# A change to a kernel

A Trainium2 kernel in raw Bass. Each change is traced through the code before it is run; then its result is given, and at the end why.

## The inputs

From the reference program:

~~~python
kernel_name = 'mk_decoder_preln_d1_seqx_r8_a13c59'
~~~

The reference program's inputs, by name, type and shape:

~~~text
x: float32 [4, 256, 256]
itok_BxS_13_99985: int32 [4, 256]
ctx_2048: float32 [4, 256, 256]
L0_attn_wq_codes: float32 [256, 2048]
L0_attn_wq_scales: float32 [8, 2048]
L0_attn_bq: float32 [2048]
L0_attn_wk_codes: float32 [256, 2048]
L0_attn_wk_scales: float32 [8, 2048]
L0_attn_bk: float32 [2048]
L0_attn_wv_codes: float32 [256, 2048]
L0_attn_wv_scales: float32 [8, 2048]
L0_attn_bv: float32 [2048]
L0_attn_wo_codes: float32 [2048, 256]
L0_attn_wo_scales: float32 [64, 256]
L0_attn_bo: float32 [256]
L0_ffn_router_w: float32 [32, 256]
L0_ffn_bias: float32 [32]
L0_ffn_w_gate: float32 [32, 256, 128]
L0_ffn_w_up: float32 [32, 256, 128]
L0_ffn_w_down: float32 [32, 128, 256]
L0_ffn_sw_gate: float32 [256, 128]
L0_ffn_sw_up: float32 [256, 128]
L0_ffn_sw_down: float32 [128, 256]
~~~

## The kernel

This version passes the check below. Parts that the changes do not touch are left out, as marked.

~~~python
from contextlib import ExitStack
import concourse.bass as bass
from concourse import mybir
F32 = mybir.dt.float32
F32R = mybir.dt.float32r
F16 = mybir.dt.float16
BF16 = mybir.dt.bfloat16
U32 = mybir.dt.uint32
I32 = mybir.dt.int32
ALU = mybir.AluOpType
ACT = mybir.ActivationFunctionType
AX = mybir.AxisListType
P = 128
T = 1024
D = 256
NT = T // P
KT = D // P
B, S = 4, 256
H, HD = 16, 128
FEAT = H * HD
QB = 32
G = H // 2
PAIRS = 2 * B
SCALE = float(HD) ** -0.5
EPS = 1e-5
NROUTE = 4
VOCAB = 12500
HALF = 512
NH = T // HALF
NE, TOPK, FI = 32, 4, 128
SLOTS = 128
# ... lines 32 to 39 stand in the diff
H0, VC, H1, WC = 0, 1, 2, 3
def wait(eng, sem, value):
    if isinstance(value, int) and value <= 0:
        return
    eng.wait_ge(sem, value)
def apart(eng):
    eng.nop(nofuse=True)
# ... lines 47 to 59 left out
PREP_SLOTS = {1: H0, 5: VC, 6: H1, 7: WC}
# ... lines 61 to 63 left out
class Plan:
    def __init__(self, g):
        self.g = g
        self.first = isinstance(g, int) and g == 0
        self.last = isinstance(g, int) and g == G - 1
        self.slots = slot_tiles(self.first, self.last)
        n = 0
        self.tiles = []
# ... lines 72 to 88 left out
        kind, m, hp, half = t
        at = {(Q, 0): 0, (K, 0): 1, (Q, 1): 2, (K, 1): 3}[(m, half)] + 1
# ... lines 91 to 113 left out
    def w_tile_number(self, b):
        for s, t, number, pos, place in self.tiles:
            if t[0] == "w" and t[3] == b and s < PAIRS:
# ... lines 117 to 123 stand in the diff
    body(Plan(0))
    with eng.Fori(1, G - 1) as g:
        body(Plan(g))
    body(Plan(G - 1))
def decoder_layer(nc, a, out):
    ctx = ExitStack()
    with ctx:
        def sb(name, shape, dt=F32):
            return ctx.enter_context(nc.sbuf_tensor(name, shape, dt))
        def sem(name):
            return ctx.enter_context(nc.semaphore(name))
        bank = [ctx.enter_context(nc.psum_tensor(f"bank{n}", [P, HALF], F32)) for n in range(8)]
        bS, bP, bO, bJ = bank[0:2], bank[2:4], bank[4:6], bank[6:8]
# ... lines 137 to 142 stand in the diff
        bo_b = sb("bo_b", [P, D])
        b_rows = sb("b_rows", [3 * H, HD])
        b_col = sb("b_col", [P, 3 * H])
        rw_rows = sb("rw_rows", [NE, D])
        rwT = sb("rwT", [P, KT, NE])
        rb = sb("rb", [P, NE])
        sgu = sb("sgu", [P, KT, 2, FI])
        sdn = sb("sdn", [P, D])
        iota_t = sb("iota_t", [P, TILES], F16)
        powers = sb("powers", [1, TILES // PACK, PACK])
        iota_f = sb("iota_f", [NE, NT])
        before = sb("before", [P, P], BF16)
        upto = sb("upto", [NE, NE], BF16)
        ones = sb("ones", [P, P], BF16)
# ... lines 157 to 165 left out
        oT_hi = sb("oT_hi", [P, 2, T], F32R)
# ... lines 167 to 175 stand in the diff
        rinv = sb("rinv", [P, 2, 2])
# ... lines 177 to 179 left out
        sd = sb("sd", [P, NT])
# ... lines 181 to 187 stand in the diff
        hidT = sb("hidT", [P, 2, SLOTS])
# ... lines 189 to 193 left out
        mask = sb("mask", [P, NROUTE, T])
        arena_end = nc.sbuf_base
        cursor = [arena_at]
        def later(name, shape, dt=F32):
            n = {F32: 4, I32: 4, U32: 4, F16: 2, BF16: 2}[dt]
            for m in shape[1:]:
                n *= m
            t = nc.alloc_sbuf_tensor_at(name, shape, dt, offset=cursor[0])
            cursor[0] += -(-n // 32) * 32
            assert cursor[0] <= arena_end
            return t
# ... lines 205 to 221 left out
        tiles_b = later("tiles_b", [NE, P], BF16)
        end_e = later("end_e", [NE, 1])
# ... lines 224 to 229 stand in the diff
        slot_i = later("slot_i", [P, TOPK, NT], I32)
# ... lines 231 to 237 stand in the diff
        source = later("source", [P, TILES], I32)
        src = later("src", [P, STEPS], I32)
        cursor[0] = many_at
# ... lines 241 to 248 stand in the diff
        gu_lo = pT_lo[:, :, :, :].rearrange("p a q k -> p a (q k)")
        zeros = sb("zeros", [1, P], BF16)
        d_x = [sem(f"d_x{half}") for half in range(2)]
        d_b, d_bo, d_ids, d_cw = sem("d_b"), sem("d_bo"), sem("d_ids"), sem("d_cw")
        d_w = [sem(f"d_w{c}") for c in range(4)]
        d_out = sem("d_out")
        p_const = sem("p_const")
        p_mask = sem("p_mask")
# ... lines 257 to 269 left out
        t_o, a_o, v_o = sem("t_o"), sem("a_o"), sem("v_o")
# ... lines 271 to 273 left out
        v_w = sem("v_w")
# ... lines 275 to 279 left out
        d_r, d_sw, d_h = sem("d_r"), sem("d_sw"), sem("d_h")
        d_m = sem("d_m")
        t_rw, v_rw = sem("t_rw"), sem("v_rw")
        a_hf, v_hf = sem("a_hf"), sem("v_hf")
        t_r, a_r, v_r = sem("t_r"), sem("a_r"), sem("v_r")
        t_gu, a_s, v_h = sem("t_gu"), sem("a_s"), sem("v_h")
        t_hT, a_hT, t_dn = sem("t_hT"), sem("a_hT"), sem("t_dn")
        v_sh, a_y = sem("v_sh"), sem("a_y")
# ... lines 288 to 293 stand in the diff
        bX, bG, bH, bY = bank[0:2], bank[2:4], bank[4:6], bank[6:8]
        SH = NT
        h_dram = nc.dram_tensor("h_dram", (T, D), F32, kind="Internal").ap()
        y_dram = nc.dram_tensor("y_dram", (TILES * SLOTS, D), F32, kind="Internal").ap()
        x_rows = a["x"].rearrange("b s d -> (b s) d").rearrange("(t p) d -> p t d", p=P)
        out_rows = out.rearrange("b s d -> (b s) d").rearrange("(t p) d -> p t d", p=P)
# ... lines 300 to 311 stand in the diff
                                      spread(scales[m][kt * 4:kt * 4 + 4, bass.ds(col, HD)])).then_inc(d_w[c], 16)
            elif c == VC:
                col = g * (2 * HD)
                dst_c = st_c[c][:, :, :].rearrange("p (t n) e -> p t (n e)", t=KT)
                dst_s = st_s[c][:, :, :].rearrange("p (t n) e -> p t (n e)", t=KT)
                eng.dma_start(dst_c, codes[V][:, :, bass.ds(col, 2 * HD)]).then_inc(d_w[c], 16)
                for kt in range(KT):
                    eng.dma_start(dst_s[:, kt, :],
                                  spread(scales[V][kt * 4:kt * 4 + 4, bass.ds(col, 2 * HD)])).then_inc(d_w[c], 16)
            else:
                dst_c = st_c[c][:, :, :].rearrange("p (h n) e -> p h (n e)", h=2)
                dst_s = st_s[c][:, :, :].rearrange("p (h n) e -> p h (n e)", h=2)
                eng.dma_start(dst_c, wo_codes[:, bass.ds(g * 2, 2), :]).then_inc(d_w[c], 16)
                for hp in range(2):
                    eng.dma_start(dst_s[:, hp, :],
                                  spread(a["wo_scales"][bass.ds(g * 8 + hp * 4, 4), :])).then_inc(d_w[c], 16)
        DMAS = {H0: 6, VC: 3, H1: 6, WC: 3}
        HT = NT // 2
# ... lines 330 to 333 left out
        def routed(n):
            return n // (NROUTE * KT), n // KT % NROUTE, n % KT
# ... lines 336 to 348 stand in the diff
                for c in chunks:
                    sp.wait_ge(p_wl, g * 4 + 3 + {H0: 1, VC: 2, H1: 3, WC: 4}[c])
                    load_chunk(sp, c, g + (1 if c == WC else 2))
            reload(0, (H0, VC, H1, WC))
            with sp.Fori(1, G - 2) as g:
                reload(g, (H0, VC, H1, WC))
            reload(G - 2, (WC,))
            sp.wait_ge(v_w, 4 * G + 1)
            EB = NE // 4
            for q in range(4):
                es = slice(q * EB, (q + 1) * EB)
                gate = a["w_gate"][es, :, :].rearrange("e (t p) i -> p e t i", p=P)
                up = a["w_up"][es, :, :].rearrange("e (t p) i -> p e t i", p=P)
                down = a["w_down"][es, :, :].rearrange("e p d -> p e d")
                gu = moe_w[:, es, 0:2 * D].rearrange("p e (t m) -> p e t m", t=KT)
                for t in range(KT):
                    sp.dma_start(gu[:, :, t, 0:FI], gate[:, :, t, :]).then_inc(d_m, 16)
                    sp.dma_start(gu[:, :, t, FI:2 * FI], up[:, :, t, :]).then_inc(d_m, 16)
                sp.dma_start(moe_w[:, es, 2 * D:EW], down).then_inc(d_m, 16)
            for half in range(2):
                ts = slice(half * HT, (half + 1) * HT)
                sp.wait_ge(v_ln, (4 + half + 1) * LN_STEPS)
                sp.dma_start(h_dram.rearrange("(t p) d -> p t d", p=P)[:, ts, :], h_row[:, ts, :]).then_inc(d_h, 16)
            for u in range(STEPS):
                sp.sem_inc(d_y[u], 16)
            def store(it):
                for u in range(STEPS):
                    sp.wait_ge(a_y, it * STEPS + u + 1)
                    sp.dma_start(y_dram[bass.ds((it * STEPS + u) * SLOTS, SLOTS), :], ysb[:, u, :]).then_inc(d_y[u], 16)
# ... lines 378 to 384 stand in the diff
        def _(pool):
            def prep(c, wm, load_count, free=None):
                wait(pool, d_w[c], load_count)
                pool.tensor_tensor(st_c[c][:, :, :], st_c[c][:, :, :], st_s[c][:, :, :], ALU.mult).then_inc(p_wm, 1)
                wait(pool, p_wm, wm)
                wait(pool, a_wh, wm)
                pool.tensor_tensor(w_lo[c][:, :, :], st_c[c][:, :, :], w_hi[c][:, :, :], ALU.subtract).then_inc(p_wl, 1)
            pool.memset(ident[:, :], 0.0).then_inc(p_const, 1)
            pool.memset(zeros[:, :], 0.0).then_inc(p_const, 1)
# ... lines 394 to 431 stand in the diff
                half, e, ft = routed(n)
                pool.wait_ge(a_z, n + 1)
                pool.tensor_tensor(gact[:, n % 4, :], gact[:, n % 4, :], mask[:, e, half * HALF:(half + 1) * HALF],
                                   ALU.mult).then_inc(p_gm, 1)
# ... lines 436 to 446 left out
            def gathers(it, first):
                for u in range(STEPS):
                    index = source[:, u:u + 1]
                    if not first:
                        wait(pool, t_x, (it - 1) * STEPS + (u + PACK if u % PACK == 0 else u + 1))
                        if u % PACK == 0:
                            pool.tensor_copy(src[:, u:u + PACK], source[:, bass.ds(it * STEPS + u, PACK)]).then_inc(p_src, 1)
                            wait(pool, p_src, (it - 1) * (STEPS // PACK) + u // PACK + 1)
                        apart(pool)
                        index = src[:, u:u + 1]
# ... lines 457 to 470 stand in the diff
            tiles = range(half * HT, (half + 1) * HT)
            hs = slice(half * HT, (half + 1) * HT)
            def statistics():
                for t in tiles:
                    dve.bn_stats(bn[:, t, :], src[:, t, :]).then_inc(v_ln, 1)
            def variances():
                for i, t in enumerate(tiles):
                    dve.wait_ge(v_ln, base + i + 1)
                    dve.bn_aggr(mv[:, t, :], bn[:, t, :]).then_inc(v_ln, 1)
                dve.wait_ge(v_ln, base + 2 * HT)
                dve.tensor_scalar(var[:, hs], mv[:, hs, 1], EPS, None, ALU.add).then_inc(v_ln, 1)
            def reciprocals():
                dve.wait_ge(a_sd, 2 * n + half + 1)
                k = base + 2 * HT + 1
                dve.reciprocal(rstd[:, hs], sd[:, hs]).then_inc(v_ln, 1)
                dve.wait_ge(v_ln, k + 1)
                dve.tensor_tensor(nt1[:, hs], rstd[:, hs], rstd[:, hs], ALU.mult).then_inc(v_ln, 1)
                dve.wait_ge(v_ln, k + 2)
                dve.tensor_tensor(nt1[:, hs], nt1[:, hs], var[:, hs], ALU.mult).then_inc(v_ln, 1)
                dve.wait_ge(v_ln, k + 3)
                dve.tensor_scalar(nt1[:, hs], nt1[:, hs], -0.5, 1.5, ALU.mult, ALU.add).then_inc(v_ln, 1)
                dve.wait_ge(v_ln, k + 4)
                dve.tensor_tensor(rstd[:, hs], rstd[:, hs], nt1[:, hs], ALU.mult).then_inc(v_ln, 1)
                dve.wait_ge(v_ln, k + 5)
            def rows():
                for t in tiles:
                    dve.tensor_scalar(h_row[:, t, :], src[:, t, :], mv[:, t, 0:1], rstd[:, t:t + 1],
                                      ALU.subtract, ALU.mult).then_inc(v_ln, 1)
            return statistics, variances, reciprocals, rows
        def ln_scalar(act, n, half):
            act.wait_ge(v_ln, (2 * n + half) * LN_STEPS + 2 * HT + 1)
            hs = slice(half * HT, (half + 1) * HT)
            act.activation(sd[:, hs], var[:, hs], ACT.Sqrt).then_inc(a_sd, 1)
        def ln_tensor(pe, n, half, banks):
            for kt in range(KT):
                for i in range(HT):
                    t = half * HT + i
                    pe.wait_ge(v_ln, (2 * n + half + 1) * LN_STEPS - HT + i + 1)
                    mm = pe.transpose(banks[kt][:, i * P:i * P + P], h_row[:, t, kt * P:kt * P + P], ident[:, :])
                mm.then_inc(t_ln, 1)
        def ln_high(act, n, half, banks):
            for kt in range(KT):
                act.wait_ge(t_ln, 4 * n + 2 * half + kt + 1)
                act.copy(hT_hi[:, kt, half * HALF:(half + 1) * HALF], banks[kt][:, :]).then_inc(a_ln, 1)
        def ln_low(dve, n, half, banks):
            sl = slice(half * HALF, (half + 1) * HALF)
            for kt in range(KT):
                dve.wait_ge(a_ln, 4 * n + 2 * half + kt + 1)
                dve.tensor_tensor(hT_lo[:, kt, sl], banks[kt][:, :], hT_hi[:, kt, sl], ALU.subtract).then_inc(v_lnlo, 1)
        FIRST = [bank[2:4], bank[4:6]]
        @block.tensor
        def _(pe):
# ... lines 523 to 525 left out
                return pe.matmul(o, l_hi, r_hi, start=False, stop=stop, skip_group_check=share)
# ... lines 527 to 540 stand in the diff
                if pl is not None:
                    which, value = pl.freed(pos)
                    wait(pe, {"qk": v_qk, "v": v_v, "w": v_w, "ctx": v_c}[which], value)
                elif pos >= 2:
                    wait(pe, v_qk, pos - 1)
# ... lines 546 to 602 left out
            def attend(pl, i):
# ... lines 604 to 609 left out
                for kt in range(2):
                    mm = mm3(bO[i % 2][:, 0:S], v_hi[:, 2 * b + kt, hp, :], v_lo[:, 2 * b + kt, hp, :],
# ... lines 612 to 617 stand in the diff
                for i in range(PAIRS + (DRAIN + 1 if pl.last else 0)):
# ... lines 619 to 640 left out
            def post(n):
                half, e, ft = routed(n)
                pe.wait_ge(v_g, n + 1)
                for j in range(4):
                    yb = ENDS[half][j // 2][:, (j % 2) * D:(j % 2) * D + D]
# ... lines 646 to 656 stand in the diff
                    zero(0 if n == 1 else 1)
# ... lines 658 to 660 left out
                    post(n - BEHIND)
# ... lines 662 to 674 stand in the diff
                gate_up(n, None, lambda kt: hT_f[:, kt, n * P:(n + 1) * P])
# ... lines 676 to 720 left out
            for t in range(NT):
                mm = pe.matmul(bank[1][0:NE, 0:1], member[:, t, :], ones[:, 0:1], start=t == 0, stop=t == NT - 1)
            mm.then_inc(t_r, 1)
# ... lines 724 to 726 left out
            pe.matmul(bank[2][0:NE, 0:1], upto[:, :], tiles_b[:, 0:1], start=True, stop=True)
# ... lines 728 to 755 stand in the diff
                        row_turn(j + 1, 0, it + 1)
# ... lines 757 to 763 stand in the diff
                        hidden_turn(u - 1 + STEPS)
# ... lines 765 to 800 stand in the diff
                src = bJ[pos % 2]
# ... lines 802 to 815 left out
                apart(act)
# ... lines 817 to 823 stand in the diff
                        p = pl.pair(i)
                        wait(act, v_max, p + 1)
                        wait(act, t_pT, p - 3 if not (pl.first and i < 4) else 0)
                        for qt in range(2):
                            ex = act.activation(prob[:, i % 4, qt, :], bS[i % 2][:, qt * S:(qt + 1) * S], ACT.Exp,
                                                bias=nmax[:, i % 2, qt:qt + 1], scale=SCALE,
# ... lines 830 to 838 left out
                    if not (pl.first and i < ATTEND) and i < PAIRS + ATTEND:
# ... lines 840 to 846 left out
                        act.activation(oT_hi[:, hp, b * S:(b + 1) * S], bO[j % 2][:, 0:S], ACT.Identity,
# ... lines 848 to 855 stand in the diff
                            kind = {VC: "v", H1: "qk", WC: "w"}[c]
                            wait(act, t_j, [tile[2] for tile in pl.tiles if tile[1][0] == kind and tile[0] < PAIRS][-1] + 1)
# ... lines 858 to 903 left out
            def trip(it, first, last):
                for u in range(STEPS + (2 if last else 0)):
                    j = it * STEPS + u
                    if u < STEPS:
                        silu(u, j + SH)
                    if not (first and u < 1) and u < STEPS + 1:
                        hidden_copy(u - 1 + STEPS, j - 1 + SH)
                    if not (first and u < 2):
                        wait(act, t_dn, j - 1 + SH)
                        s = (u - 2) % STEPS
                        if not first:
                            wait(act, d_y[s], (it + 1 if u >= 2 else it) * 16)
                        act.copy(ysb[:, s, :], bY[u % 2][:, 0:D]).then_inc(a_y, 1)
            trip(0, True, False)
            with act.Fori(1, TRIPS - 1) as it:
                trip(it, False, False)
# ... lines 920 to 935 stand in the diff
                src = bJ[pos % 2]
# ... lines 937 to 951 left out
                else:
                    wait(dve, a_qk, pos + 1 if pl is None else pl.qk_count(t))
                    g_h = 0 if pl is None else (pl.g + (1 if kind == "next" else 0)) * 2 + hp
                    dve.scalar_tensor_tensor(out=qk_lo[:, hp, m, n * HALF:(n + 1) * HALF], in0=src[:, :],
                                             scalar=b_col[:, bass.ds(g_h + m * H, 1)],
# ... lines 957 to 962 stand in the diff
                    if i < PAIRS:
# ... lines 964 to 988 left out
                    if not (pl.first and i < ATTEND) and i < PAIRS + ATTEND:
# ... lines 990 to 993 left out
                        dve.scalar_tensor_tensor(out=oT_lo[:, hp, b * S:(b + 1) * S], in0=bO[j % 2][:, 0:S],
                                                 scalar=b_col[:, bass.ds(head, 1)], in1=oT_hi[:, hp, b * S:(b + 1) * S],
                                                 op0=ALU.add, op1=ALU.subtract).then_inc(v_o, 1)
                    if pl.last and i == PAIRS + 2:
                        dve.wait_ge(v_w, 4 * G - 1)
                        for part in ln_vector(dve, 1, 0, x_acc):
                            part()
# ... lines 1001 to 1011 stand in the diff
            def add_routed(half):
# ... lines 1013 to 1038 left out
            def add_shared(t):
                dve.wait_ge(t_dn, t + 1)
                dve.tensor_tensor(x_acc[:, t, :], bY[t % 2][:, 0:D], x_acc[:, t, :], ALU.add).then_inc(v_sh, 1)
# ... lines 1042 to 1071 left out
            dve.tensor_tensor(member[:, :, :].rearrange("p t e -> p e t"), two[:, :, 0, :], two[:, :, 1, :],
                              ALU.add).then_inc(v_r, 1)
# ... lines 1074 to 1096 stand in the diff
            with nc.allow_low_precision(reason="integers under 2 ** 20"):
                dve.tensor_reduce(packed[:, :], expert[:, :].rearrange("p (w i) -> p w i", i=PACK), AX.X, ALU.add).then_inc(v_r, 1)
# ... lines 1099 to 1109 left out
            own(dve.tensor_tensor(in_tile[:, :, :], iota_tc[:, :, :], part_h[:, 0, :].unsqueeze(1).to_broadcast([P, TILES, CH]),
                                  ALU.is_equal))
# ... lines 1112 to 1117 stand in the diff
            own(dve.tensor_reduce(gain[:, :, :], work[:, :, :, :].rearrange("p e k t -> p k t e"), AX.X, ALU.add))
            own(dve.tensor_reduce(gsum[:, :], gain[:, :, :].rearrange("p k t -> p t k"), AX.X, ALU.add))
# ... lines 1120 to 1126 left out
            def trip(it, last):
                for u in range(STEPS):
                    j = it * STEPS + u
                    if u < STEPS - 1 or not last:
                        row_copy(j + 1, u + 1)
                    product(u, j + SH)
            row_copy(0, 0)
# ... lines 1134 to 1148 stand in the diff
        **{n: f"L0_ffn_{n}" for n in ("router_w", "bias", "w_gate", "w_up", "w_down",
                                      "sw_gate", "sw_up", "sw_down")}}
# ... lines 1151 to 1165 left out
~~~

## The check

Each version is built for the chip and then run in the instruction-level simulator with its race detector on. The run must end, and the outputs must be finite and agree with the reference within bounds. A version can fail by a data race, a semaphore race, a deadlock, NaN or inf, wrong values, a read of memory that it has not written, or a refusal by the build. The simulator fills memory that was never written with NaN and refuses most reads of bytes that still belong to an earlier tile.

## Change 1, to the kernel above

~~~diff
--- before.py
+++ after.py
@@ -32,8 +32,9 @@
 TILES = (T * TOPK + NE * (SLOTS - 1)) // SLOTS + 1
 STEPS = 8
 TRIPS = TILES // STEPS
+LAST = 2
 PACK = 4
-assert TRIPS * STEPS == TILES == 64
+assert TRIPS * STEPS == TILES == 64 and STEPS == 2 * PACK
 CH = TOPK * NT
 EW = 3 * D
 Q, K, V, W = 0, 1, 2, 3
@@ -117,7 +118,7 @@
                 return number
     def weights(self, chunk, ahead):
         if ahead == 0 and self.first and chunk != WC:
-            return {H0: 1, VC: 2, H1: 3}[chunk]
+            return {H0: 1, H1: 2, VC: 3}[chunk]
         base = self.g * 4 + 3 if (ahead or chunk == WC) else (self.g - 1) * 4 + 3
         return base + {H0: 1, VC: 2, H1: 3, WC: 4}[chunk] - (3 if (self.last and chunk == WC and not ahead) else 0)
 def over_groups(eng, body):
@@ -137,6 +138,7 @@
         Z_BANKS = bank[2:6]
         ENDS = [bank[0:2], bank[6:8]]
         ident = sb("ident", [P, P])
+        yg_at = [nc.sbuf_base]
         x_in = sb("x_in", [P, NT, D])
         h_row = sb("h_row", [P, NT, D])
         x_acc = sb("x_acc", [P, NT, D])
@@ -167,9 +169,11 @@
         oT_lo = sb("oT_lo", [P, 2, T], F32R)
         moe_w = nc.alloc_sbuf_tensor_at("moe_w", [P, NE, EW], F32, offset=moe_at)
         assert nc.sbuf_base >= moe_at + NE * EW * 4
+        yg_at.append(nc.sbuf_base)
         prob = sb("prob", [P, 4, 2, S])
         pT_hi = sb("pT_hi", [P, 2, 2, S], F32R)
         pT_lo = sb("pT_lo", [P, 2, 2, S], F32R)
+        yg = [nc.alloc_sbuf_tensor_at(f"yg{n}", [P, 2, NT, D], F32, offset=at) for n, at in enumerate(yg_at)]
         rmax = sb("rmax", [P, 2, 2])
         nmax = sb("nmax", [P, 2, 2])
         rsum = sb("rsum", [P, 2, 2])
@@ -181,7 +185,9 @@
         rstd = sb("rstd", [P, NT])
         nt1 = sb("nt1", [P, NT])
         ids = sb("ids", [P, T], I32)
+        xg_at = nc.sbuf_base
         cw = sb("cw", [P, NROUTE, KT, D])
+        xg_last = nc.alloc_sbuf_tensor_at("xg_last", [P, LAST * STEPS, D], F32, offset=xg_at)
         hT_f = cw[:, :, :, :].rearrange("p (k a) t d -> p k (a t d)", k=KT)
         sg = sb("sg", [P, 2, FI])
         hid = sb("hid", [P, 2, FI])
@@ -224,6 +230,7 @@
         past = later("past", [NE, TILES], BF16)
         expert = later("expert", [1, TILES])
         packed = later("packed", [1, TILES // PACK], I32)
+        used = later("used", [1, 1], I32)
         base = later("base", [P, NE])
         place = later("place", [P, NE, NT])
         slot_f = later("slot_f", [P, TOPK, NT])
@@ -231,7 +238,6 @@
         part_i = later("part_i", [P, 2, CH], I32)
         part_h = later("part_h", [P, 2, CH], F16)
         in_tile = later("in_tile", [P, TILES, CH], F16)
-        in_slot_at = cursor[0]
         in_slot = later("in_slot", [P, SLOTS, CH], F16)
         gain = later("gain", [P, TOPK, NT])
         gsum = later("gsum", [P, NT])
@@ -241,8 +247,6 @@
         xT = later("xT", [P, 2, D])
         xg = later("xg", [P, STEPS, D])
         ysb = later("ysb", [P, STEPS, D])
-        cursor[0] = in_slot_at
-        yg = later("yg", [P, NT, D])
         gact = x_in[:, :, :].rearrange("p (a t) d -> p a (t d)", a=4)
         gm = prob[:, :, :, :].rearrange("p a q k -> p a (q k)")
         gu_hi = pT_hi[:, :, :, :].rearrange("p a q k -> p a (q k)")
@@ -288,6 +292,7 @@
         t_x, v_x = sem("t_x"), sem("v_x")
         d_g = [sem(f"d_g{u}") for u in range(STEPS)]
         d_y = [sem(f"d_y{u}") for u in range(STEPS)]
+        d_gl = [sem(f"d_gl{n}") for n in range(LAST * STEPS)]
         d_yg = [sem(f"d_yg{t}") for t in range(NT)]
         v_own = sem("v_own")
         p_src, v_cmb = sem("p_src"), sem("v_cmb")
@@ -300,12 +305,13 @@
         codes = [a[f"w{n}_codes"].rearrange("(t p) n -> p t n", p=P) for n in "qkv"]
         scales = [a[f"w{n}_scales"] for n in "qkv"]
         wo_codes = a["wo_codes"].rearrange("(h p) n -> p h n", p=P)
-        def load_chunk(eng, c, g):
+        def load_chunk(eng, c, g, parts=(Q, K)):
             def spread(rows):
                 return rows.unsqueeze(1).to_broadcast([rows.shape[0], QB, rows.shape[1]])
             if c in (H0, H1):
                 col = g * (2 * HD) + (0 if c == H0 else HD)
-                for j, m in enumerate((Q, K)):
+                for m in parts:
+                    j = (Q, K).index(m)
                     eng.dma_start(st_c[c][:, KT * j:KT * j + KT, :], codes[m][:, :, bass.ds(col, HD)]).then_inc(d_w[c], 16)
                     for kt in range(KT):
                         eng.dma_start(st_s[c][:, KT * j + kt, :],
@@ -336,13 +342,17 @@
         block = ctx.enter_context(nc.Block())
         @block.sync
         def _(sp):
-            for half in range(2):
+            def load_x(eng, half):
                 ts = slice(half * HT, (half + 1) * HT)
-                sp.dma_start(x_in[:, ts, :], x_rows[:, ts, :]).then_inc(d_x[half], 16)
-            for c in (H0, VC, H1):
-                load_chunk(sp, c, 0)
+                eng.dma_start(x_in[:, ts, :], x_rows[:, ts, :]).then_inc(d_x[half], 16)
+            load_x(sp, 0)
+            load_chunk(sp, H0, 0, (Q,))
+            load_x(sp, 1)
+            load_chunk(sp, H1, 0)
+            load_chunk(sp, VC, 0)
             load_chunk(sp, WC, 0)
-            for c, n in ((H0, 1), (VC, 2), (H1, 3)):
+            sp.dma_start(bo_b[:, :], a["bo"].unsqueeze(0).to_broadcast([P, D])).then_inc(d_bo, 16)
+            for c, n in ((H0, 1), (H1, 2), (VC, 3)):
                 sp.wait_ge(p_wl, n)
                 load_chunk(sp, c, 1)
             def reload(g, chunks):
@@ -378,7 +388,7 @@
             with sp.Fori(0, TRIPS) as it:
                 store(it)
             for t in range(0, NT, 2):
-                sp.wait_ge(v_cmb, (TOPK - 1) * NT + t + 2)
+                sp.wait_ge(v_cmb, (t + 2) * TOPK)
                 sp.dma_start(out_rows[:, t:t + 2, :], x_acc[:, t:t + 2, :]).then_inc(d_out, 16)
             sp.wait_ge(d_out, 16 * (NT // 2))
         @block.gpsimd
@@ -394,38 +404,47 @@
             pool.wait_ge(p_const, 2)
             pool.affine_select(out=ident[:, :], in_=ident[:, :], compare_op=ALU.not_equal, fill=1.0,
                                base=0, pattern=[[-1, P]], channel_multiplier=1).then_inc(p_const, 1)
-            for n, c in enumerate((H0, VC, H1)):
+            for n, c in enumerate((H0, H1, VC)):
                 prep(c, n + 1, 16 * DMAS[c])
-            for half in range(2):
-                pool.wait_ge(d_x[half], 16)
-            pool.wait_ge(d_bo, 16)
-            pool.tensor_tensor(x_acc[:, :, :], x_in[:, :, :],
-                               bo_b[:, :].unsqueeze(1).to_broadcast([P, NT, D]), ALU.add).then_inc(v_w, 1)
-            pool.wait_ge(d_ids, 16)
-            per = VOCAB // NROUTE
-            for e in range(NROUTE):
-                pool.tensor_scalar(mask[:, e, :], ids[:, :], float(per * e) if e else float(per), None,
-                                   ALU.is_ge if e else ALU.is_lt).then_inc(p_mask, 1)
-            pool.wait_ge(p_mask, NROUTE)
-            for e in range(1, NROUTE - 1):
-                pool.tensor_tensor(mask[:, e, :], mask[:, e, :], mask[:, e + 1, :], ALU.subtract).then_inc(p_mask, 1)
-            pool.iota(iota_t[:, :], pattern=[[1, TILES]], base=0, channel_multiplier=0,
-                      allow_small_or_imprecise_dtypes=True).then_inc(p_const, 1)
-            pool.iota(iota_f[:, :], pattern=[[SLOTS, NT]], base=0, channel_multiplier=0,
-                      allow_small_or_imprecise_dtypes=True).then_inc(p_const, 1)
-            pool.memset(ones[:, :], 1.0).then_inc(p_const, 1)
-            for i in range(PACK):
-                pool.memset(powers[:, :, i:i + 1], float(NE ** i)).then_inc(p_const, 1)
-            pool.wait_ge(p_const, 6 + PACK)
-            pool.affine_select(out=before[:, :], in_=ones[:, :], compare_op=ALU.is_gt, fill=0.0,
-                               base=0, pattern=[[1, P]], channel_multiplier=-1).then_inc(p_const, 1)
-            pool.affine_select(out=upto[:, :], in_=ones[0:NE, 0:NE], compare_op=ALU.is_ge, fill=0.0,
-                               base=0, pattern=[[1, NE]], channel_multiplier=-1).then_inc(p_const, 1)
+            def add_bias():
+                for half in range(2):
+                    pool.wait_ge(d_x[half], 16)
+                pool.wait_ge(d_bo, 16)
+                pool.tensor_tensor(x_acc[:, :, :], x_in[:, :, :],
+                                   bo_b[:, :].unsqueeze(1).to_broadcast([P, NT, D]), ALU.add).then_inc(v_w, 1)
+            def masks():
+                pool.wait_ge(d_ids, 16)
+                per = VOCAB // NROUTE
+                for e in range(NROUTE):
+                    pool.tensor_scalar(mask[:, e, :], ids[:, :], float(per * e) if e else float(per), None,
+                                       ALU.is_ge if e else ALU.is_lt).then_inc(p_mask, 1)
+                pool.wait_ge(p_mask, NROUTE)
+                for e in range(1, NROUTE - 1):
+                    pool.tensor_tensor(mask[:, e, :], mask[:, e, :], mask[:, e + 1, :], ALU.subtract).then_inc(p_mask, 1)
+            def constants():
+                pool.iota(iota_t[:, :], pattern=[[1, TILES]], base=0, channel_multiplier=0,
+                          allow_small_or_imprecise_dtypes=True).then_inc(p_const, 1)
+                pool.iota(iota_f[:, :], pattern=[[SLOTS, NT]], base=0, channel_multiplier=0,
+                          allow_small_or_imprecise_dtypes=True).then_inc(p_const, 1)
+                pool.memset(ones[:, :], 1.0).then_inc(p_const, 1)
+                for i in range(PACK):
+                    pool.memset(powers[:, :, i:i + 1], float(NE ** i)).then_inc(p_const, 1)
+                pool.wait_ge(p_const, 6 + PACK)
+                pool.affine_select(out=before[:, :], in_=ones[:, :], compare_op=ALU.is_gt, fill=0.0,
+                                   base=0, pattern=[[1, P]], channel_multiplier=-1).then_inc(p_const, 1)
+                pool.affine_select(out=upto[:, :], in_=ones[0:NE, 0:NE], compare_op=ALU.is_ge, fill=0.0,
+                                   base=0, pattern=[[1, NE]], channel_multiplier=-1).then_inc(p_const, 1)
             def body(pl):
                 g = pl.g
+                if pl.last:
+                    masks()
                 for c in ((WC,) if pl.last else (H0, VC, H1, WC)):
                     ahead = 0 if c == WC else 1
                     prep(c, pl.weights(c, ahead), (g + ahead) * (16 * DMAS[c]) + 16 * DMAS[c])
+                    if pl.first and c == H0:
+                        add_bias()
+                    if pl.first and c == WC:
+                        constants()
             over_groups(pool, body)
             pool.wait_ge(p_mask, 2 * NROUTE - 2)
             for n in range(RSTEPS):
@@ -457,14 +476,20 @@
                     pool.indirect_dma_start(out=xg[:, u, :], out_offset=None, in_=h_dram,
                                             in_offset=bass.IndirectOffsetOnAxis(ap=index, axis=0)).then_inc(d_g[u], 16)
             gathers(0, True)
-            with pool.Fori(1, TRIPS) as it:
+            with pool.Fori(1, TRIPS - LAST) as it:
                 gathers(it, False)
+            pool.wait_ge(t_gu, SH)
+            for n in range(LAST * STEPS):
+                index = source[:, (TRIPS - LAST) * STEPS + n:(TRIPS - LAST) * STEPS + n + 1]
+                pool.indirect_dma_start(out=xg_last[:, n, :], out_offset=None, in_=h_dram,
+                                        in_offset=bass.IndirectOffsetOnAxis(ap=index, axis=0)).then_inc(d_gl[n], 16)
+            tiles = pool.value_load(used[0:1, 0:1], min_val=1, max_val=TILES)
             for u in range(STEPS):
-                pool.wait_ge(d_y[u], 16 * TRIPS + 16)
-            for k in range(TOPK):
-                for t in range(NT):
-                    wait(pool, v_cmb, (k - 1) * NT + t + 1)
-                    pool.indirect_dma_start(out=yg[:, t, :], out_offset=None, in_=y_dram,
+                pool.wait_ge(d_y[u], (tiles + (STEPS - 1 - u)) // STEPS * 16 + 16)
+            apart(pool)
+            for t in range(NT):
+                for k in range(TOPK):
+                    pool.indirect_dma_start(out=yg[k // 2][:, k % 2, t, :], out_offset=None, in_=y_dram,
                                             in_offset=bass.IndirectOffsetOnAxis(ap=slot_i[:, k, t:t + 1], axis=0)).then_inc(d_yg[t], 16)
         def ln_vector(dve, n, half, src):
             base = (2 * n + half) * LN_STEPS
@@ -527,14 +552,8 @@
             pe.wait_ge(p_const, 3)
             pe.wait_ge(d_b, 16 * 3)
             pe.transpose(bJ[0][:, 0:3 * H], b_rows[:, :], ident[0:3 * H, 0:3 * H]).then_inc(t_b, 1)
-            pe.wait_ge(d_r, 32)
-            for kt in range(KT):
-                mm = pe.transpose(bJ[1][:, kt * NE:(kt + 1) * NE], rw_rows[:, kt * P:(kt + 1) * P], ident[0:NE, 0:NE])
-            mm.then_inc(t_rw, 1)
-            for half in range(2):
-                ln_tensor(pe, 0, half, FIRST[half])
+            ln_tensor(pe, 0, 0, FIRST[0])
             pe.wait_ge(v_b, 1)
-            pe.wait_ge(v_rw, 1)
             def proj_tile(pl, tile, number, pos, final=False):
                 kind, m, hp, n = tile
                 o = bJ[pos % 2]
@@ -612,6 +631,8 @@
                              pT_hi[:, i % 2, kt, :], pT_lo[:, i % 2, kt, :], kt == 0, kt == 1)
                 mm.then_inc(t_o, 1)
             for pos, t in enumerate(PRO_TILES):
+                if pos == 2:
+                    ln_tensor(pe, 0, 1, FIRST[1])
                 pe.wait_ge(v_lnlo, 2 + 2 * t[3])
                 proj_tile(None, t, pos, pos)
             def body(pl):
@@ -646,11 +667,18 @@
                     mm = mm3(yb, gu_hi[:, n % 2, j * P:(j + 1) * P], gu_lo[:, n % 2, j * P:(j + 1) * P],
                              cT_hi[:, e, ft, :], cT_lo[:, e, ft, :], False, e == NROUTE - 1 and ft == KT - 1, True)
                 mm.then_inc(t_y, 1)
+            pe.wait_ge(d_r, 32)
+            pe.wait_ge(v_o, G * PAIRS)
+            for kt in range(KT):
+                mm = pe.transpose(bank[5][:, kt * NE:(kt + 1) * NE], rw_rows[:, kt * P:(kt + 1) * P], ident[0:NE, 0:NE])
+            mm.then_inc(t_rw, 1)
             pe.wait_ge(v_c, NROUTE)
             ln_tensor(pe, 1, 0, ENDS[0])
             for n in range(RSTEPS + BEHIND):
                 if n % (RSTEPS // 2) == 0 and n < RSTEPS:
                     pe.wait_ge(v_lnlo, 6 if n == 0 else 8)
+                if n == 3:
+                    pe.wait_ge(v_rw, 1)
                 if n < RSTEPS:
                     pre(n)
                 if n in (1, RSTEPS // 2 + 1):
@@ -662,13 +690,13 @@
             def gate_up(n, e, xT_of):
                 for kt in range(KT):
                     w = sgu[:, kt, :, :].rearrange("p a i -> p (a i)") if e is None else \
-                        moe_w[:, :, :].rearrange("p e m -> p (e m)")[:, bass.ds(e * EW + kt * 2 * FI, 2 * FI)]
+                        moe_w[:, :, :].rearrange("p e m -> p (e m)")[:, bass.ds(e + kt * 2 * FI, 2 * FI)]
                     mm = pe.matmul(bG[n % 2][:, 0:2 * FI], xT_of(kt), w, start=kt == 0, stop=kt == KT - 1)
                 mm.then_inc(t_gu, 1)
             def hidden_turn(n):
                 pe.transpose(bH[n % 2][:, 0:SLOTS], hid[:, n % 2, :], ident[:, :]).then_inc(t_hT, 1)
             def down(n, e):
-                w = moe_w[:, :, :].rearrange("p e m -> p (e m)")[:, bass.ds(e * EW + 2 * D, D)]
+                w = moe_w[:, :, :].rearrange("p e m -> p (e m)")[:, bass.ds(e + 2 * D, D)]
                 pe.matmul(bY[n % 2][:, 0:D], hidT[:, n % 2, :], w, start=True, stop=True).then_inc(t_dn, 1)
             def shared_gate_up(n):
                 wait(pe, v_h, n - 1)
@@ -728,28 +756,39 @@
             pe.matmul(bank[3][:, 0:NE], tiles_b[:, :], before[0:NE, 0:NE], start=True, stop=True).then_inc(t_r, 1)
             shared_down(SH - 1)
             pe.wait_ge(v_r, R_PAST)
-            pe.matmul(bank[1][0:1, 0:TILES], ones[0:NE, 0:1], past[:, :], start=True, stop=True).then_inc(t_r, 1)
+            pe.matmul(bank[1][0:1, 0:TILES], ones[0:NE, 0:1], past[:, :], start=True, stop=True)
+            pe.matmul(bank[1][0:1, TILES:TILES + 1], ones[0:NE, 0:1], tiles_b[:, 0:1], start=True, stop=True).then_inc(t_r, 1)
             pe.wait_ge(v_r, R_HOT)
             for c in range(CH):
                 mm = pe.matmul(bank[0][:, 0:TILES], in_slot[:, :, c], in_tile[:, :, c], start=c == 0, stop=c == CH - 1)
             mm.then_inc(t_r, 1)
-            def experts(word):
+            at = [pe.alloc_register(f"at{i}") for i in range(STEPS)]
+            def load_experts(word, first):
                 apart(pe)
                 v = pe.value_load(packed[0:1, bass.ds(word, 1)], min_val=0, max_val=NE ** PACK - 1)
-                return [pe.snap((v // (NE ** i)) % NE) for i in range(PACK)]
+                for i in range(PACK):
+                    pe.reg_mov(at[first + i], (v // NE ** i % NE) * EW)
+            def column(tile):
+                return pe.snap(at[tile % STEPS], min_val=0, max_val=(NE - 1) * EW)
             def row_turn(j, u, it):
-                wait(pe, d_g[u], it * 16 + 16)
+                if isinstance(it, int) and it >= TRIPS - LAST:
+                    n = j - (TRIPS - LAST) * STEPS
+                    pe.wait_ge(d_gl[n], 16)
+                    rows = xg_last[:, n, :]
+                else:
+                    wait(pe, d_g[u], it * 16 + 16)
+                    rows = xg[:, u, :]
                 wait(pe, v_x, j - 1)
                 for kt in range(KT):
-                    mm = pe.transpose(bX[u % 2][:, kt * SLOTS:(kt + 1) * SLOTS], xg[:, u, kt * P:(kt + 1) * P], ident[:, :])
+                    mm = pe.transpose(bX[u % 2][:, kt * SLOTS:(kt + 1) * SLOTS], rows[:, kt * P:(kt + 1) * P], ident[:, :])
                 mm.then_inc(t_x, 1)
             def trip(it, first, last):
-                words = STEPS // PACK
-                es = [0] * PACK if first else experts(it * words - 1)
                 for u in range(STEPS + (2 if last else 0)):
                     j = it * STEPS + u
-                    if u < STEPS and u % PACK == 0:
-                        es += experts(it * words + u // PACK)
+                    if u == 2:
+                        load_experts(it * 2 + 1, PACK)
+                    if u == PACK + 2 and not last:
+                        load_experts(it * 2 + 2, 0)
                     if u < STEPS - 1:
                         row_turn(j + 1, u + 1, it)
                     elif u == STEPS - 1 and not last:
@@ -757,7 +796,7 @@
                     if u < STEPS:
                         wait(pe, v_x, j + 1)
                         wait(pe, v_h, j - 1 + SH)
-                        gate_up(u, es[PACK + u], lambda kt: xT[:, u % 2, kt * SLOTS:(kt + 1) * SLOTS])
+                        gate_up(u, column(u), lambda kt: xT[:, u % 2, kt * SLOTS:(kt + 1) * SLOTS])
                     if not (first and u < 1) and u < STEPS + 1:
                         wait(pe, v_h, j + SH)
                         wait(pe, a_hT, j - 2 + SH)
@@ -765,36 +804,30 @@
                     if not (first and u < 2):
                         wait(pe, a_hT, j - 1 + SH)
                         wait(pe, a_y, 0 if first and u < 4 else j - 3)
-                        down(u - 2 + STEPS, es[PACK + u - 2])
+                        down(u - 2 + STEPS, column(u - 2))
             pe.wait_ge(v_r, R_SOURCE)
             pe.wait_ge(v_sh, SH)
             pe.wait_ge(d_m, 16 * 20)
+            load_experts(0, 0)
             row_turn(0, 0, 0)
             trip(0, True, False)
-            with pe.Fori(1, TRIPS - 1) as it:
+            with pe.Fori(1, TRIPS - LAST - 1) as it:
                 trip(it, False, False)
-            trip(TRIPS - 1, False, True)
+            for it in range(TRIPS - LAST - 1, TRIPS):
+                trip(it, False, it == TRIPS - 1)
         @block.scalar
         def _(act):
+            load_chunk(act, H0, 0, (K,))
             for n, nm in enumerate(("bq", "bk", "bv")):
                 act.dma_start(b_rows[n * H:(n + 1) * H, :], a[nm].rearrange("(h d) -> h d", d=HD)).then_inc(d_b, 16)
-            act.dma_start(bo_b[:, :], a["bo"].unsqueeze(0).to_broadcast([P, D])).then_inc(d_bo, 16)
-            act.dma_start(ids[:, :], a["tok"].rearrange("b s -> (b s)").unsqueeze(0).to_broadcast([P, T])).then_inc(d_ids, 16)
-            act.dma_start(rw_rows[:, :], a["router_w"]).then_inc(d_r, 16)
-            act.dma_start(rb[:, :], a["bias"].unsqueeze(0).to_broadcast([P, NE])).then_inc(d_r, 16)
-            act.dma_start(sgu[:, :, 0, :], a["sw_gate"].rearrange("(t p) i -> p t i", p=P)).then_inc(d_sw, 16)
-            act.dma_start(sgu[:, :, 1, :], a["sw_up"].rearrange("(t p) i -> p t i", p=P)).then_inc(d_sw, 16)
-            act.dma_start(sdn[:, :], a["sw_down"]).then_inc(d_sw, 16)
-            act.dma_start(cw[:, :, :, :], a["ctx"].rearrange("e (t p) d -> p e t d", p=P)).then_inc(d_cw, 16)
             def weights_high(c, count):
                 wait(act, p_wm, count)
                 act.copy(w_hi[c][:, :, :], st_c[c][:, :, :]).then_inc(a_wh, 1)
-            for half in range(2):
-                ln_scalar(act, 0, half)
-            for n, c in enumerate((H0, VC, H1)):
-                weights_high(c, n + 1)
-            for half in range(2):
-                ln_high(act, 0, half, FIRST[half])
+            ln_scalar(act, 0, 0)
+            weights_high(H0, 1)
+            ln_scalar(act, 0, 1)
+            ln_high(act, 0, 0, FIRST[0])
+            weights_high(H1, 2)
             act.wait_ge(v_b, 1)
             def proj_high(pl, t, number, pos):
                 kind, m, hp, n = t
@@ -817,7 +850,17 @@
                 act.activation(qk_hi[:, hp, m, n * HALF:(n + 1) * HALF], src[:, :], ACT.Identity,
                                bias=b_col[:, bass.ds(g_h + m * H, 1)]).then_inc(a_qk, 1)
             for pos, t in enumerate(PRO_TILES):
+                if pos == 2:
+                    ln_high(act, 0, 1, FIRST[1])
                 proj_high(None, t, pos, pos)
+            weights_high(VC, 3)
+            act.dma_start(ids[:, :], a["tok"].rearrange("b s -> (b s)").unsqueeze(0).to_broadcast([P, T])).then_inc(d_ids, 16)
+            act.dma_start(rw_rows[:, :], a["router_w"]).then_inc(d_r, 16)
+            act.dma_start(rb[:, :], a["bias"].unsqueeze(0).to_broadcast([P, NE])).then_inc(d_r, 16)
+            act.dma_start(sgu[:, :, 0, :], a["sw_gate"].rearrange("(t p) i -> p t i", p=P)).then_inc(d_sw, 16)
+            act.dma_start(sgu[:, :, 1, :], a["sw_up"].rearrange("(t p) i -> p t i", p=P)).then_inc(d_sw, 16)
+            act.dma_start(sdn[:, :], a["sw_down"]).then_inc(d_sw, 16)
+            act.dma_start(cw[:, :, :, :], a["ctx"].rearrange("e (t p) d -> p e t d", p=P)).then_inc(d_cw, 16)
             def body(pl):
                 for i in range(PAIRS + (DRAIN + 1 if pl.last else 0)):
                     if i < PAIRS:
@@ -848,8 +891,8 @@
                                        bias=b_col[:, bass.ds(head, 1)]).then_inc(a_o, 1)
                     for t, number, pos, final in pl.of_slot(i, 1):
                         proj_high(pl, t, number, pos)
-                    if i in PREP_SLOTS and not (pl.last and i != 7):
-                        c = PREP_SLOTS[i]
+                    if (i in PREP_SLOTS and not pl.last) or (i == PAIRS - 2 and pl.last):
+                        c = WC if pl.last else PREP_SLOTS[i]
                         if c == H0:
                             wait(act, t_j, pl.tiles[0][2])
                         elif c != WC or not pl.first:
@@ -920,16 +963,18 @@
             trip(TRIPS - 1, False, True)
         @block.vector
         def _(dve):
-            for half in range(2):
-                dve.wait_ge(d_x[half], 16)
-                for part in ln_vector(dve, 0, half, x_in):
-                    part()
+            dve.wait_ge(d_x[0], 16)
+            for part in ln_vector(dve, 0, 0, x_in):
+                part()
             dve.wait_ge(t_b, 1)
             dve.tensor_copy(b_col[:, :], bJ[0][:, 0:3 * H]).then_inc(v_b, 1)
-            dve.wait_ge(t_rw, 1)
-            dve.tensor_copy(rwT[:, :, :].rearrange("p k e -> p (k e)"), bJ[1][:, 0:KT * NE]).then_inc(v_rw, 1)
-            for half in range(2):
-                ln_low(dve, 0, half, FIRST[half])
+            dve.wait_ge(d_x[1], 16)
+            statistics, variances, reciprocals, rows = ln_vector(dve, 0, 1, x_in)
+            statistics()
+            variances()
+            ln_low(dve, 0, 0, FIRST[0])
+            reciprocals()
+            rows()
             dve.wait_ge(v_b, 1)
             def proj_low(pl, t, number, pos, final=False):
                 kind, m, hp, n = t
@@ -957,6 +1002,8 @@
                                              in1=qk_hi[:, hp, m, n * HALF:(n + 1) * HALF],
                                              op0=ALU.add, op1=ALU.subtract).then_inc(v_qk, 1)
             for pos, t in enumerate(PRO_TILES):
+                if pos == 2:
+                    ln_low(dve, 0, 1, FIRST[1])
                 proj_low(None, t, pos, pos)
             def body(pl):
                 for i in range(PAIRS + (DRAIN + 2 if pl.last else 0)):
@@ -1001,11 +1048,13 @@
             over_groups(dve, body)
             statistics, variances, reciprocals, rows = ln_vector(dve, 1, 1, x_acc)
             dve.wait_ge(v_w, 4 * G + 1)
+            ln_low(dve, 1, 0, ENDS[0])
             statistics()
-            ln_low(dve, 1, 0, ENDS[0])
             variances()
             reciprocals()
             rows()
+            dve.wait_ge(t_rw, 1)
+            dve.tensor_copy(rwT[:, :, :].rearrange("p k e -> p (k e)"), bank[5][:, 0:KT * NE]).then_inc(v_rw, 1)
             def routed_low(n):
                 dve.wait_ge(a_g, n + 1)
                 dve.tensor_tensor(gu_lo[:, n % 2, :], gm[:, n % 4, :], gu_hi[:, n % 2, :], ALU.subtract).then_inc(v_g, 1)
@@ -1074,23 +1123,22 @@
             for t in (2, 3):
                 add_shared(t)
                 product(t + 4, t + 4)
-            add_shared(4)
-            add_shared(5)
             dve.wait_ge(p_const, 8 + PACK)
             dve.wait_ge(t_r, 2)
             own(dve.tensor_copy(count[:, :], bank[1][0:NE, 0:1]))
             own(dve.tensor_scalar(over[:, :], iota_f[:, :], count[:, 0:1], None, ALU.is_lt))
             own(dve.tensor_reduce(tiles_e[:, :], over[:, :], AX.X, ALU.add))
             dve.tensor_scalar(tiles_b[:, :], ones[0:NE, :], tiles_e[:, 0:1], None, ALU.mult).then_inc(v_r, 1)
-            add_shared(6)
+            add_shared(4)
+            add_shared(5)
             dve.wait_ge(t_r, 3)
             own(dve.tensor_copy(end_e[:, :], bank[2][0:NE, 0:1]))
             dve.tensor_scalar(past[:, :], iota_t[0:NE, :], end_e[:, 0:1], None, ALU.is_ge).then_inc(v_r, 1)
             own(dve.tensor_scalar(base[:, :], bank[3][:, 0:NE], float(SLOTS), None, ALU.mult))
             own(dve.tensor_tensor(place[:, :, :].rearrange("p e t -> p t e"), bank[0][:, 0:NT * NE].rearrange("p (t e) -> p t e", e=NE),
                                   base[:, :].unsqueeze(1).to_broadcast([P, NT, NE]), ALU.add))
-            add_shared(7)
             dve.wait_ge(t_r, 4)
+            dve.tensor_copy(used[:, :], bank[1][0:1, TILES:TILES + 1])
             own(dve.tensor_scalar(expert[:, :], bank[1][0:1, 0:TILES], float(NE - 1), None, ALU.min))
             own(dve.tensor_tensor(expert[:, :].rearrange("p (w i) -> p w i", i=PACK), expert[:, :].rearrange("p (w i) -> p w i", i=PACK),
                                   powers[:, :, :], ALU.mult))
@@ -1112,6 +1160,8 @@
             dve.tensor_tensor(in_tile[:, :, :], in_tile[:, :, :], tok_id[:, :, :], ALU.mult).then_inc(v_r, 1)
             dve.wait_ge(t_r, 5)
             dve.tensor_copy(source[:, :], bank[0][:, 0:TILES]).then_inc(v_r, 1)
+            add_shared(6)
+            add_shared(7)
             own(dve.tensor_tensor(work[:, :, :, :], hot[:, :, :, :],
                                   score[:, :, :].rearrange("p t e -> p e t").unsqueeze(2).to_broadcast([P, NE, TOPK, NT]),
                                   ALU.mult))
@@ -1134,15 +1184,13 @@
             with dve.Fori(0, TRIPS - 1) as it:
                 trip(it, False)
             trip(TRIPS - 1, True)
-            for k in range(TOPK):
-                for t in range(NT):
-                    dve.wait_ge(d_yg[t], k * 16 + 16)
-                    if k == 0:
-                        dve.wait_ge(v_sh, t + 1)
-                    else:
-                        dve.wait_ge(v_cmb, (k - 1) * NT + t + 1)
-                    dve.scalar_tensor_tensor(out=x_acc[:, t, :], in0=yg[:, t, :], scalar=gain[:, k, t:t + 1],
-                                             in1=x_acc[:, t, :], op0=ALU.mult, op1=ALU.add).then_inc(v_cmb, 1)
+            dve.wait_ge(v_sh, NT)
+            for t in range(NT):
+                dve.wait_ge(d_yg[t], TOPK * 16)
+                for k in range(TOPK):
+                    ins = dve.scalar_tensor_tensor(out=x_acc[:, t, :], in0=yg[k // 2][:, k % 2, t, :], scalar=gain[:, k, t:t + 1],
+                                                   in1=x_acc[:, t, :], op0=ALU.mult, op1=ALU.add).then_inc(v_cmb, 1)
+                    dve.wait_ge(v_cmb, t * TOPK + k + 1)
 _INS = {"x": "x", "tok": "itok_BxS_13_99985", "ctx": "ctx_2048",
         **{n: f"L0_attn_{n}" for n in ("wq_codes", "wq_scales", "bq", "wk_codes", "wk_scales", "bk",
                                        "wv_codes", "wv_scales", "bv", "wo_codes", "wo_scales", "bo")},
~~~

### Trace

1. The hunks in order:
 - Constants: `LAST = 2`, `STEPS == 2 * PACK`.
 - `weights()`: group 0 order becomes H0, H1, VC.
 - `yg` leaves the arena. `yg0` starts at the base before `x_in`, `yg1` at the base before `prob`, each `[P, 2, NT, D]`.
 - `xg_at` is taken before `cw`; `xg_last`, `[P, LAST * STEPS, D]`, is placed there.
 - `used` enters the arena. Semaphores `d_gl` are added.
 - `load_chunk` gains `parts`; SP and ACT share the first loads. SP takes `bo`; other ACT loads move later.
 - Output stores wait on `v_cmb` in a new numbering.
 - Pool: bias, masks and constants are moved; the last 16 gathers go to `xg_last`; the combine gathers start by `used`.
 - PE, ACT and DVE: first layer norm split by half; router transpose moved to `bank[5]`; expert columns kept in registers `at`; shared adds moved; combine loop made t-major.

2. Prologue. Pool does H0, H1, VC with `prep(c, n + 1, 16 * DMAS[c])`; ACT does `weights_high(H0, 1)`, `(H1, 2)`, then `(VC, 3)` after the projection tiles. The counts agree with `weights()`. `d_w[H0]` gets 3 increments from SP and 3 from ACT, and Pool waits for 96, which is all of them. Only full multiples from all six DMAs meet that wait, so two issuing queues do no harm.

3. Can the split layer norm deadlock? DVE runs half 0, copies `b_col`, runs `statistics()` and `variances()` of half 1, then `ln_low(dve, 0, 0, ...)`, which needs `a_ln` of 1 and 2. ACT reaches `ln_high` half 0 after `ln_scalar(act, 0, 1)`, which needs only the variances already issued. PE transposes half 0 after `v_ln` of half 0. Half 1 then goes round at `pos == 2`, with DVE's `rows()` already issued. Its banks are 4 and 5, while projection tiles use 6 and 7. No cycle appears.

4. Router transpose. PE waits `v_o >= G * PAIRS` = 64 before writing `bank[5]`; each `v_o` increment is a read of `bO` that also takes `oT_hi`, so ACT's read came before it. DVE copies `bank[5]` after `rows()` and increments `v_rw`. `Z_BANKS` holds bank 5, and `pe.wait_ge(v_rw, 1)` stands before `pre(3)`. The body of `pre` is left out; bank 5 being the fourth of `Z_BANKS` fits n = 3.

5. Expert registers. `load_experts(0, 0)` fills `at[0..3]`; u = 2 fills `at[4..7]`; u = 6 fills `at[0..3]` for the next trip. At u = 5 `down` takes `column(3)`, at u = 6 `column(4)`, so the overwrite at 6 is late enough. At u = 0 and 1 of the next trip `column(-2)` and `column(-1)` are registers 6 and 7, overwritten only at u = 2. In the last trip u = 8 and 9 take 6 and 7. The value is already times `EW`, at most 31 * 768, and the slices drop their own `* EW`. The columns are right.

6. `yg0`: 2 * 8 * 256 * 4 = 16384 bytes. `x_in` and `h_row` are 8192 each, so it covers exactly these two. `yg1`: `prob` 8192, `pT_hi` 4096, `pT_lo` 4096, together 16384. These are finished with before the expert trips. Each k and t has its own slice, so the removed `v_cmb` wait is not needed between gathers. `d_yg[t]` is awaited at 64, the full count of four gathers.

7. Combine start. The number of tiles j < tiles with j % 8 = u is `(tiles + 7 - u) // 8`, and `sp.sem_inc(d_y[u], 16)` adds the first 16; the wait is right. ACT waits on `d_y[s]` before refilling `ysb`, so stores on one semaphore do not overlap. Later stores may still run to `y_dram` rows past the used tiles; indices in `slot_i` name used tiles only. Whether the detector takes the gather as named rows or as the whole tensor is not settled by the printed lines.

8. `used` is written by DVE before later `v_r` increments, and lies directly after `packed`, which stays live through the trips. The overlay at `many_at` starts earlier than both and holds `xT`, `xg`, `ysb` in one run, so it cannot take `used` without taking `packed`. That suspicion closes for space.

9. `xg_last`. The lines are `xg_at = nc.sbuf_base`, `cw = sb("cw", [P, NROUTE, KT, D])`, then `xg_last = nc.alloc_sbuf_tensor_at("xg_last", [P, LAST * STEPS, D], F32, offset=xg_at)`, then `sg`, `hid`, and next `hidT`. `cw` takes 4 * 2 * 256 * 4 = 8192 bytes per partition. `xg_last` takes 2 * 8 * 256 * 4 = 16384. What lies in the second 8192?

10. Does a placed tensor move the base? For `moe_w` the code places it over existing buffers and then asserts `nc.sbuf_base >= moe_at + NE * EW * 4`; that check has content only if placement leaves the base alone. The exact cover of `yg0` and `yg1`, declared around already allocated buffers, fits the same reading. So `sg` starts at `xg_at + 8192`. `sg` and `hid` are 1024 bytes each, `hidT` 1024. Thus `xg_last[:, 8, :]` is `sg`, `[:, 9, :]` is `hid`, `[:, 10, :]` is `hidT`, and slots 11 to 15 run on over the five lines left out after `hidT`.

11. Are `sg`, `hid` and `hidT` dead then? No: `hidden_turn` transposes `hid[:, n % 2, :]` and `down` reads `hidT[:, n % 2, :]` in every trip to the last, and the names are the trip buffers of `silu` and `product`.

12. What orders the gathers? `pool.wait_ge(t_gu, SH)` covers the eight shared gate/up matmuls that read `hT_f`, that is `cw`. The preceding `Fori(1, 6)` ends with its last `t_x` waits at it = 5, (5 - 1) * 8 + 8 = 40 transposes. So the 16 gathers are issued with roughly 24 tiles still to be worked. Gather n = 9 writes `hid` while DVE writes it and PE transposes it for tiles 40 and later; n = 10 writes `hidT` likewise. No semaphore lies between them. The Trainium skill's overview calls unsynced concurrent access to the same memory a real hazard.

13. Even without overlap in time the data would suffer: `row_turn` for n = 8 reads `xg_last[:, 8, :]` in trip 7, after `silu` has rewritten `sg` in trip 6. The race comes sooner, on the first gather past n = 7.

14. Combine order on DVE: each `scalar_tensor_tensor` on `x_acc[:, t, :]` is followed by a wait at `t * TOPK + k + 1`, and SP stores after `(t + 2) * TOPK`. Correct.

15. Weighing: the overlap of `xg_last` with `sg`, `hid` and `hidT` follows from sizes alone and meets live accesses on every schedule; wrong values would come after it. The `y_dram` question is only possible and comes later. The forecast is a data race between the last gathers and the expert trips; the only doubt is whether placing a tensor raises the base.

Verdict before the run: it fails with a data race (chance of passing: 14 in 100).

### Result

The version failed with a data race.

~~~text
RaceCondition: Single-core race (core 0)
WRITE(xg_last_52) without proper synchronization with prior op READ(sg) which is DVE instruction #879, but this WRITE is only synchronized with DVE instructions through #875. The current op is SDMA packets on SWDGE queue 0 (qPoolDynamic) engines 0,1,2,3,4,5,6,7,8,9,10,11,12,13,14,15 (#56 on engine 0).
Prior Instruction I-6287 : DVE TensorTensor wait:S[t_hT]>=R[DVE_tmp_6267] out=[dt.float32@hid_set:[[256, 128], [1, 128]]] in=[dt.float32@bank2_set+128:[[512, 128], [1, 128]], dt.float32@sg_set:[[256, 128], [1, 128]]] op=AluOpType.mult  update:S[v_h]++1
Current Instruction I-660 :  PL DMACopy out=[dt.float32@xg_last_52_set+2048:[[4096, 128], [1, 256]]] in=[dt.float32@h_dram_set:[[256, 1024], [1, 256]], dt.int32@source_85_set+56:[[64, 128], [1, 1]], R[Pool_last_index_658]] queue=qPoolDynamic mode=Copy oob_is_err=True cce_op=AluOpType.bypass single_packet=False ant_dge_precooked=False  update:S[d_gl8]+=16
~~~

## Trying a fix

Steps 9 to 12: `xg_last_52_set+2048` is tile 8, on `sg`, read by DVE #879 while the `d_gl8` gather is ordered only through #875. `cw` holds eight tiles; the other eight need dead bytes. `in_slot`, exactly 8192 bytes, is dead, vacated by old `yg`, and needs no growth.

~~~diff
--- before.py
+++ after.py
@@ -188,5 +188,5 @@
         xg_at = nc.sbuf_base
         cw = sb("cw", [P, NROUTE, KT, D])
-        xg_last = nc.alloc_sbuf_tensor_at("xg_last", [P, LAST * STEPS, D], F32, offset=xg_at)
+        xg_last = [nc.alloc_sbuf_tensor_at("xg_last0", [P, STEPS, D], F32, offset=xg_at)]
         hT_f = cw[:, :, :, :].rearrange("p (k a) t d -> p k (a t d)", k=KT)
         sg = sb("sg", [P, 2, FI])
@@ -239,4 +239,5 @@
         part_h = later("part_h", [P, 2, CH], F16)
         in_tile = later("in_tile", [P, TILES, CH], F16)
+        in_slot_at = cursor[0]
         in_slot = later("in_slot", [P, SLOTS, CH], F16)
         gain = later("gain", [P, TOPK, NT])
@@ -248,4 +249,6 @@
         xg = later("xg", [P, STEPS, D])
         ysb = later("ysb", [P, STEPS, D])
+        cursor[0] = in_slot_at
+        xg_last.append(later("xg_last1", [P, STEPS, D]))
         gact = x_in[:, :, :].rearrange("p (a t) d -> p a (t d)", a=4)
         gm = prob[:, :, :, :].rearrange("p a q k -> p a (q k)")
@@ -482,5 +485,5 @@
             for n in range(LAST * STEPS):
                 index = source[:, (TRIPS - LAST) * STEPS + n:(TRIPS - LAST) * STEPS + n + 1]
-                pool.indirect_dma_start(out=xg_last[:, n, :], out_offset=None, in_=h_dram,
+                pool.indirect_dma_start(out=xg_last[n // STEPS][:, n % STEPS, :], out_offset=None, in_=h_dram,
                                         in_offset=bass.IndirectOffsetOnAxis(ap=index, axis=0)).then_inc(d_gl[n], 16)
             tiles = pool.value_load(used[0:1, 0:1], min_val=1, max_val=TILES)
@@ -775,5 +778,5 @@
                     n = j - (TRIPS - LAST) * STEPS
                     pe.wait_ge(d_gl[n], 16)
-                    rows = xg_last[:, n, :]
+                    rows = xg_last[n // STEPS][:, n % STEPS, :]
                 else:
                     wait(pe, d_g[u], it * 16 + 16)
~~~

Each half is 8 * 256 * 4 = 8192 bytes, the size of `cw` and of `in_slot`. PE reads `in_slot` before the trips, and Pool's `t_x` waits order the gathers after that. The overlay at `many_at` must end before the live `packed`, so it should not meet this place. The main risk is a hidden fault: the early combine gathers may be taken as reading all of `y_dram` while later stores run. Chance of passing: 77 in 100.

The patched version passed the check.

The run confirms that moving slots 8 to 15 of `xg_last` ends the race, with `LAST = 2` and the early combine kept; a chip was not tried. It cures the fault and adds no wait. "Tile 8" in the cause is false: it is slot 8, tile 48 + 8 = 56. That the overlay misses `in_slot` rests partly on the left-out line for `many_at`. `LAST = 1` would also fit `cw`, giving up eight early gathers.

## Why change 1 failed

The check's rule decides: two accesses to the same bytes, one of them a write, need an order. Before the change every gather from `h_dram` went to `xg`, whose slots are reused only after a `t_x` wait, and the printed lines laid no gather buffer over `sg`, `hid` or `hidT`. A chip can be harmed even if no two accesses meet in time: once the gather has landed, a SiLU of trip 6 can write `sg` before PE, at the end of that trip, transposes slot 8 from it.

The trace in hindsight. The forecast was right. Steps 9 and 10 decided it, and the message confirms that placing a tensor leaves the base alone.

False in part: step 13, which puts the `row_turn` for n = 8 in trip 7. PE calls it in trip 6, at `u == STEPS - 1`, as `row_turn(j + 1, 0, it + 1)`; it still comes after that trip's earlier `silu` steps, so the conclusion holds.

Step 4 rested on the left-out body of `pre`, and step 11 partly on the left-out bodies of `silu` and `product`; the message supplies the DVE read of `sg`.

Step 7's doubt about `y_dram` was still open after the first run, which stopped earlier. The patched version keeps the early combine gathers as they were and passes, so the check found no race between them and the later stores.

To carry over. When a buffer is laid over another by a fixed offset, work out from its byte size, with the constant that scales it, which buffers it reaches. Every earlier read or write of those bytes must be ordered before its first write, and any later write to them by the old buffers' users must be ordered after its last read.
